# A change to a kernel

A Trainium2 kernel in raw Bass. Each change is traced through the code before it is run; then its result is given, and at the end why.

## The inputs

From the reference program:

~~~python
kernel_name = 'mk_adaln_d1_jaxref_r8_b8add2'
~~~

The reference program's inputs, by name, type and shape:

~~~text
L0_attn_x: float32 [8, 512, 128]
L0_attn_W_in: float32 [256, 128]
L0_attn_conv_w: float32 [128, 3]
L0_attn_W_x: float32 [96, 128]
L0_attn_W_dt: float32 [128, 64]
L0_attn_b_dt: float32 [128]
L0_attn_A_log: float32 [128, 16]
L0_attn_D_param: float32 [128]
L0_attn_W_C: float32 [128, 16]
L0_attn_W_out: float32 [128, 128]
L0_ffn_gate_w: float32 [2, 128]
L0_ffn_w1: float32 [2, 128, 512]
L0_ffn_b1: float32 [2, 512]
L0_ffn_w2: float32 [2, 512, 128]
L0_ffn_b2: float32 [2, 128]
L0_ffn_sw1: float32 [128, 512]
L0_ffn_sb1: float32 [512]
L0_ffn_sw2: float32 [512, 128]
L0_ffn_sb2: float32 [128]
L0_c: float32 [8, 128]
L0_wmod: float32 [128, 768]
~~~

## The kernel

This version passes the check below.

~~~python
from contextlib import ExitStack
import numpy as np
import concourse.bass as bass
from concourse import mybir
FP32 = mybir.dt.float32
ALU = mybir.AluOpType
ACT = mybir.ActivationFunctionType
BATCH, T, D = 8, 512, 128
STATES, RANK, HIDDEN, EXPERTS = 16, 64, 512, 2
NETS = EXPERTS + 1
HCH = HIDDEN // 128
TILES = NETS * HCH
PAIR = 2
GROUPS = STATES // PAIR
ADDS = GROUPS - 1
LN_EPS, DT_EPS, GATE_FLOOR = 1e-5, 1e-5, 0.25
A_RING = 3
BU_RING = 4
S_RING = 4
G_RING = 3
EARLY_TILES = 5
LATE_TILES = TILES - EARLY_TILES
POOL_GROUPS = (0, 3, 6)
DVE_GROUPS = tuple(g for g in range(GROUPS) if g not in POOL_GROUPS)
COLS = {}
_at = 0
for _name, _n in (("conv", 3), ("b_dt", 1), ("a_log", STATES), ("d", 1), ("b1", TILES), ("b2", NETS),
                  ("c", BATCH), ("gate", EXPERTS)):
    COLS[_name] = (_at, _at + _n)
    _at += _n
N_COLS = _at
CHUNKS = T // 128
AHEAD = 2
X_LOADS = [(0, 1), (1, 2), (2, 4), (4, 6), (6, 8)]
XN_BANKS = 3
PE_TAPS = 2
TAPS = 3
DT_RING = 2
def adaln_kernel(nc, x, xT, cols, conv_rows, wsq, wmod, wlow, w1, w2, ident, b_dram, outT):
    ctx = ExitStack()
    with ctx:
        def sb(name, shape, dt=FP32):
            return ctx.enter_context(nc.sbuf_tensor(name, shape, dt))
        def sem(name):
            return ctx.enter_context(nc.semaphore(name))
        cols_sb = sb("cols_sb", [128, N_COLS])
        wsq_sb = sb("wsq_sb", [128, 3 * D + STATES])
        wmod_sb = sb("wmod_sb", [128, 6 * D])
        wlow_sb = sb("wlow_sb", [RANK, 4 * D])
        w1_sb = sb("w1_sb", [128, NETS, HIDDEN])
        w2_sb = sb("w2_sb", [128, NETS, HCH, D])
        ident_sb = sb("ident_sb", [128, 128])
        conv_rep = sb("conv_rep", [128, TAPS, D])
        w_taps = sb("w_taps", [128, TAPS, D])
        cen = sb("cen", [128, 128])
        mean_mat = sb("mean_mat", [128, 128])
        gate_diff = sb("gate_diff", [128, 1])
        gate_rep = sb("gate_rep", [128, 128])
        m_dt = sb("m_dt", [128, D])
        m_c = sb("m_c", [128, D])
        a_pos = sb("a_pos", [128, STATES])
        a_neg = sb("a_neg", [128, STATES])
        b2_sum = sb("b2_sum", [128, 1])
        b2_gb = sb("b2_gb", [128, BATCH])
        c_silu = sb("c_silu", [128, BATCH])
        mod = sb("mod", [128, 6, BATCH])
        g_sign = sb("g_sign", [128, 2, BATCH])
        g_size = sb("g_size", [128, 2, BATCH])
        ones_col = sb("ones_col", [128, 1])
        eps_col = sb("eps_col", [128, 1])
        def col(name, i=0, n=1):
            return cols_sb[:, COLS[name][0] + i:COLS[name][0] + i + n]
        w_xc, w_z, w_out = (wsq_sb[:, k * D:(k + 1) * D] for k in range(3))
        w_b = wsq_sb[:, 3 * D:3 * D + STATES]
        x_res = sb("x_res", [128, BATCH * T])
        xs_all = sb("xs_all", [128, BATCH * T])
        zs_all = sb("zs_all", [128, BATCH * T])
        conv_all, h1_all = xs_all, zs_all
        a_stats = sb("a_stats", [128, BATCH * CHUNKS, 6])
        a_mean = sb("a_mean", [128, BATCH * CHUNKS])
        a_diff = sb("a_diff", [128, BATCH * CHUNKS])
        a_var = sb("a_var", [128, BATCH * CHUNKS])
        a_rstd = sb("a_rstd", [128, BATCH * CHUNKS])
        half_neg = sb("half_neg", [128, BATCH * CHUNKS])
        dt_ring = sb("dt_ring", [128, DT_RING, T])
        dt_log = sb("dt_log", [128, T])
        u_two = sb("u_two", [128, 2, T])
        b_sb = sb("b_sb", [STATES, T])
        b_rep = sb("b_rep", [128, GROUPS, PAIR, T])
        bu_ring = sb("bu_ring", [128, BU_RING, PAIR, T])
        s_ring = sb("s_ring", [128, S_RING, PAIR, T])
        x_tok = s_ring[:].rearrange("p r s t -> p (r s t)").rearrange("p (b c d) -> p b c d", b=BATCH, c=CHUNKS)
        s_acc = sb("s_acc", [128, PAIR, T])
        s_sum = sb("s_sum", [128, T])
        y_sb = sb("y_sb", [128, T])
        x2_two = sb("x2_two", [128, 2, T])
        sq2 = sb("sq2", [128, T])
        rstd_sb = sb("rstd_sb", [128, T])
        x2_norm = sb("x2_norm", [128, T])
        h2 = sb("h2", [128, NETS, T])
        g_ring = sb("g_ring", [128, G_RING, T])
        net_sb = sb("net_sb", [128, T])
        out_sb = sb("out_sb", [128, T])
        bank = ctx.enter_context(nc.psum_tensor("bank", [128, 8, 512], FP32))
        prep = bank[:, 3, :]
        u_ps, b_bank = bank[:, 3, :], bank[0:STATES, 5, :]
        net_out, misc = bank[:, 6, :], bank[:, 7, :]
        ld_cols, ld_wsq, ld_wmod, ld_wlow = sem("ld_cols"), sem("ld_wsq"), sem("ld_wmod"), sem("ld_wlow")
        ld_w1, ld_w2, ld_ident, ld_xT = sem("ld_w1"), sem("ld_w2"), sem("ld_ident"), sem("ld_xT")
        ld_conv, taps_set = sem("ld_conv"), sem("taps_set")
        ld_x = [sem(f"ld_x_{n}") for n in range(len(X_LOADS))]
        cen_set, consts_set, gate_sub, gate_set = sem("cen_set"), sem("consts_set"), sem("gate_sub"), sem("gate_set")
        cond_done, mod_mm, mod_step, mod_done = sem("cond_done"), sem("mod_mm"), sem("mod_step"), sem("mod_done")
        low_mm, low_done, a_exp_done, a_ready = sem("low_mm"), sem("low_done"), sem("a_exp_done"), sem("a_ready")
        stats_done, moments_done, rstd_done = sem("stats_done"), sem("moments_done"), sem("rstd_done")
        xn_done, xnt_mm, h1_done, xc_mm, z_mm = sem("xn_done"), sem("xnt_mm"), sem("h1_done"), sem("xc_mm"), sem("z_mm")
        conv_mid, conv_done, zs_done, xs_done = sem("conv_mid"), sem("conv_done"), sem("zs_done"), sem("xs_done")
        b_mm, b_copied, b_stored, dt_mm = sem("b_mm"), sem("b_copied"), sem("b_stored"), sem("dt_mm")
        b_loaded = [sem(f"b_loaded_{g}") for g in range(GROUPS)]
        dt_abs, dt_relu, dt_exp, dt_ln, dt_done = (sem("dt_abs"), sem("dt_relu"), sem("dt_exp"), sem("dt_ln"),
                                                   sem("dt_done"))
        u_done, u_copied, decay_done, scan_done = sem("u_done"), sem("u_copied"), sem("decay_done"), sem("scan_done")
        bu_dve, bu_pool, added, sum_done = sem("bu_dve"), sem("bu_pool"), sem("added"), sem("sum_done")
        last_added = sem("last_added")
        c_mm, cs_done, y_done, o_mm = sem("c_mm"), sem("cs_done"), sem("y_done"), sem("o_mm")
        attn_done, x2_done, cen2_mm, sq2_done = sem("attn_done"), sem("x2_done"), sem("cen2_mm"), sem("sq2_done")
        var2_mm, ln2_done, rstd2_done = sem("var2_mm"), sem("ln2_done"), sem("rstd2_done")
        xn2_done, h2_done, gate_mm = sem("xn2_done"), sem("h2_done"), sem("gate_mm")
        first_done, second_done = sem("first_done"), sem("second_done")
        hid_mm, hid_done, net_mm, net_scaled = sem("hid_mm"), sem("hid_done"), sem("net_mm"), sem("net_scaled")
        out_done, stored = sem("out_done"), sem("stored")
        LAST = BATCH - 1
        def seq(tile, b):
            return tile[:, b * T:(b + 1) * T]
        def var_bank(j):
            return bank[:, 4 if j < LAST else 0, :]
        def hidden_bank(n):
            return bank[:, 4 + n % 2, :]
        def wait_bu(eng, i, g):
            if g in POOL_GROUPS:
                eng.wait_ge(bu_pool, len(POOL_GROUPS) * i + POOL_GROUPS.index(g) + 1)
            else:
                eng.wait_ge(bu_dve, len(DVE_GROUPS) * i + DVE_GROUPS.index(g) + 1)
        def wait_bu_slot(eng, i, g):
            before = GROUPS * i + g - BU_RING
            if before >= 0:
                eng.wait_ge(scan_done, PAIR * before + PAIR)
        block = ctx.enter_context(nc.Block())
        @block.sync
        def _(sp):
            x_v = x.rearrange("b (c p) d -> p b c d", p=128)
            def load_x(n):
                first, end = X_LOADS[n]
                sp.dma_start(x_tok[:, first:end], x_v[:, first:end]).then_inc(ld_x[n], 16)
            def store_b(p):
                sp.wait_ge(b_copied, p + 1)
                sp.dma_start(b_dram[p], b_sb[:]).then_inc(b_stored, 16)
            def spread_b(p, g):
                if g == 0:
                    sp.wait_ge(b_stored, 16 * (p + 1))
                if p > 0:
                    wait_bu(sp, p - 1, g)
                rows = b_dram[p, PAIR * g:PAIR * g + PAIR, :].partition_broadcast(128)
                sp.dma_start(b_rep[:, g], rows).then_inc(b_loaded[g], 16)
            def store_out(f):
                sp.wait_ge(out_done, f + 1)
                sp.dma_start(outT[:, f * T:(f + 1) * T], out_sb[:]).then_inc(stored, 16)
            load_x(0)
            sp.dma_start(ident_sb[:], ident).then_inc(ld_ident, 16)
            load_x(1)
            sp.dma_start(wsq_sb[:], wsq).then_inc(ld_wsq, 16)
            sp.dma_start(conv_rep[:], conv_rows.partition_broadcast(128)).then_inc(ld_conv, 16)
            load_x(2)
            sp.dma_start(wlow_sb[:], wlow).then_inc(ld_wlow, 16)
            load_x(3)
            load_x(4)
            sp.dma_start(w1_sb[:], w1).then_inc(ld_w1, 16)
            sp.dma_start(w2_sb[:], w2).then_inc(ld_w2, 16)
            sp.dma_start(x_res[:], xT).then_inc(ld_xT, 16)
            store_b(0)
            for g in range(GROUPS):
                spread_b(0, g)
            store_b(1)
            for i in range(BATCH + 2):
                for g in range(GROUPS):
                    if i + 1 < BATCH:
                        spread_b(i + 1, g)
                    if g == 4 and 0 <= i - 2:
                        store_out(i - 2)
                if i + 2 < BATCH:
                    store_b(i + 2)
            sp.wait_ge(stored, 16 * BATCH)
        @block.tensor
        def _(pe):
            def transposes(b):
                pe.wait_ge(xn_done, CHUNKS * (b + 1))
                if b >= XN_BANKS:
                    pe.wait_ge(h1_done, b - XN_BANKS + 1)
                for c in range(CHUNKS):
                    last = nc.tensor.transpose(bank[:, b % XN_BANKS, c * 128:(c + 1) * 128], x_tok[:, b, c], ident_sb[:])
                last.then_inc(xnt_mm, 1)
            def project(b):
                pe.wait_ge(h1_done, b + 1)
                out = bank[:, 4 + b % 2, :]
                if b - 2 >= PE_TAPS:
                    pe.wait_ge(conv_done, 2 * (b - 1 - PE_TAPS))
                elif b >= 2:
                    pe.wait_ge(xs_done, b - 1)
                if b >= PE_TAPS:
                    nc.tensor.matmul(out, w_xc, seq(h1_all, b), start=True, stop=True).then_inc(xc_mm, 1)
                else:
                    if b == 0:
                        pe.wait_ge(taps_set, 1)
                    h1 = seq(h1_all, b)
                    nc.tensor.matmul(out, w_taps[:, 1], h1, start=True, stop=False)
                    nc.tensor.matmul(out[:, 1:T], w_taps[:, 0], h1[:, 0:T - 1], start=False, stop=False)
                    nc.tensor.matmul(out[:, 0:T - 1], w_taps[:, 2], h1[:, 1:T], start=False, stop=True).then_inc(xc_mm, 1)
                if b >= 2:
                    pe.wait_ge(zs_done, b - 1)
                nc.tensor.matmul(bank[:, 6 + b % 2, :], w_z, seq(h1_all, b), start=True, stop=True).then_inc(z_mm, 1)
            pe.wait_ge(ld_wmod, 16)
            pe.wait_ge(cond_done, 1)
            for m in range(6):
                last = nc.tensor.matmul(prep[:, m * BATCH:(m + 1) * BATCH], wmod_sb[:, m * D:(m + 1) * D], c_silu[:],
                                        start=True, stop=True)
            last.then_inc(mod_mm, 1)
            pe.wait_ge(ld_ident, 16)
            for b in range(AHEAD):
                transposes(b)
            pe.wait_ge(ld_wlow, 16)
            nc.tensor.matmul(prep[:, D:2 * D], wlow_sb[:, 0:D], wlow_sb[:, D:2 * D], start=True, stop=True)
            nc.tensor.matmul(prep[:, 2 * D:3 * D], wlow_sb[:, 2 * D:3 * D], wlow_sb[:, 3 * D:4 * D],
                             start=True, stop=True).then_inc(low_mm, 1)
            pe.wait_ge(ld_wsq, 16)
            for b in range(BATCH):
                project(b)
                if b + AHEAD < BATCH:
                    transposes(b + AHEAD)
                if b == 1:
                    pe.wait_ge(mod_step, 1)
                    pe.wait_ge(low_done, 2)
                    pe.wait_ge(xs_done, 1)
                    nc.tensor.matmul(prep[0:STATES], w_b, seq(xs_all, 0), start=True, stop=True).then_inc(b_mm, 1)
                if b == 2:
                    pe.wait_ge(b_copied, 1)
                    nc.tensor.matmul(prep, m_dt[:], seq(xs_all, 0), start=True, stop=True).then_inc(dt_mm, 1)
            pe.wait_ge(ld_w1, 16)
            pe.wait_ge(ld_w2, 16)
            pe.wait_ge(gate_set, 1)
            pe.wait_ge(cen_set, 2)
            pe.wait_ge(conv_done, 2 * (BATCH - PE_TAPS))
            pe.wait_ge(xs_done, BATCH)
            pe.wait_ge(zs_done, BATCH)
            def b_projection(p, f):
                if f >= 0:
                    pe.wait_ge(hid_done, TILES * (f + 1))
                elif p > 1:
                    pe.wait_ge(b_copied, p)
                nc.tensor.matmul(b_bank, w_b, seq(xs_all, p), start=True, stop=True).then_inc(b_mm, 1)
            def dt_projection(p, j):
                if j >= 0:
                    pe.wait_ge(first_done, j + 1)
                elif p > 1:
                    pe.wait_ge(dt_done, p)
                nc.tensor.matmul(misc, m_dt[:], seq(xs_all, p), start=True, stop=True).then_inc(dt_mm, 1)
            def c_projection(j):
                pe.wait_ge(dt_done, min(j + 3, BATCH))
                if j >= 1:
                    pe.wait_ge(first_done, j)
                nc.tensor.matmul(misc, m_c[:], seq(xs_all, j), start=True, stop=True).then_inc(c_mm, 1)
            def out_projection(j):
                pe.wait_ge(y_done, j + 1)
                nc.tensor.matmul(misc, w_out, y_sb[:], start=True, stop=True).then_inc(o_mm, 1)
            def centre2(j):
                pe.wait_ge(x2_done, j + 1)
                nc.tensor.matmul(misc, cen[:], x2_two[:, j % 2], start=True, stop=True).then_inc(cen2_mm, 1)
            def variance2(j):
                pe.wait_ge(sq2_done, j + 1)
                if j == LAST:
                    pe.wait_ge(scan_done, STATES * BATCH)
                elif j > 0:
                    pe.wait_ge(hid_done, TILES * j - 1)
                nc.tensor.matmul(var_bank(j), mean_mat[:], sq2[:], start=True, stop=True).then_inc(var2_mm, 1)
            def gate(j):
                pe.wait_ge(h2_done, j + 1)
                pe.wait_ge(xn2_done, j + 1)
                nc.tensor.matmul(misc, gate_rep[:], h2[:, 0], start=True, stop=True).then_inc(gate_mm, 1)
            def hidden(b, t):
                n = TILES * b + t
                if t == 0:
                    pe.wait_ge(h2_done, b + 1)
                if t == HCH:
                    pe.wait_ge(first_done, b + 1)
                if t == 2 * HCH:
                    pe.wait_ge(second_done, b + 1)
                if n >= 2:
                    pe.wait_ge(hid_done, n - 1)
                if t == 1:
                    pe.wait_ge(b_copied, min(b + 4, BATCH))
                e, m = divmod(t, HCH)
                nc.tensor.matmul(hidden_bank(n), w1_sb[:, e, m * 128:(m + 1) * 128], h2[:, e],
                                 start=True, stop=True).then_inc(hid_mm, 1)
            def output(b, t):
                n = TILES * b + t
                if t == 0 and b > 0:
                    pe.wait_ge(net_scaled, b)
                pe.wait_ge(hid_done, n + 1)
                e, m = divmod(t, HCH)
                nc.tensor.matmul(net_out, w2_sb[:, e, m], g_ring[:, n % G_RING],
                                 start=(t == 0), stop=(t == TILES - 1)).then_inc(net_mm, 1)
            def expert_tile(b, t):
                hidden(b, t)
                if t:
                    output(b, t - 1)
                if t == TILES - 1:
                    output(b, t)
            def last_steps():
                j, f = LAST, LAST - 1
                expert_tile(f, EARLY_TILES)
                expert_tile(f, EARLY_TILES + 1)
                out_projection(j)
                expert_tile(f, EARLY_TILES + 2)
                centre2(j)
                expert_tile(f, EARLY_TILES + 3)
                variance2(j)
                for t in range(EARLY_TILES + 4, TILES - 1):
                    expert_tile(f, t)
                gate(j)
                expert_tile(f, TILES - 1)
                for t in range(TILES):
                    expert_tile(j, t)
            for i in range(BATCH):
                j, f = i - 1, i - 2
                mix, rest = 0 <= j < BATCH, 0 <= f
                for s in range(STATES):
                    if i == 0 and s == 1:
                        b_projection(1, f)
                        dt_projection(1, j)
                    if mix and s == 2:
                        c_projection(j)
                    if mix and s == 5:
                        out_projection(j)
                    if mix and s == 7:
                        centre2(j)
                    if mix and s == 8:
                        variance2(j)
                    if i + 2 < BATCH and s == 8:
                        b_projection(i + 2, f)
                    if rest and s < LATE_TILES:
                        expert_tile(f, EARLY_TILES + s)
                    if mix and s == 11:
                        gate(j)
                    if mix and s >= STATES - EARLY_TILES:
                        expert_tile(j, s - (STATES - EARLY_TILES))
                    if i + 2 < BATCH and s == 13:
                        dt_projection(i + 2, j)
                    if i == LAST and s == 14:
                        c_projection(LAST)
            last_steps()
        @block.scalar
        def _(act):
            act.dma_start(cols_sb[:], cols).then_inc(ld_cols, 16)
            act.dma_start(wmod_sb[:], wmod).then_inc(ld_wmod, 16)
            act.wait_ge(ld_cols, 16)
            nc.scalar.activation(c_silu[:], col("c", 0, BATCH), ACT.Silu).then_inc(cond_done, 1)
            def modulate(b):
                act.wait_ge(xnt_mm, b + 1)
                nc.scalar.activation(seq(h1_all, b), bank[:, b % XN_BANKS, :], ACT.Identity, bias=mod[:, 0, b:b + 1],
                                     scale=mod[:, 1, b:b + 1]).then_inc(h1_done, 1)
            def middle_tap(b):
                act.wait_ge(xc_mm, b + 1)
                nc.scalar.activation(seq(conv_all, b), bank[:, 4 + b % 2, :], ACT.Copy,
                                     scale=col("conv", 1)).then_inc(conv_mid, 1)
            def silu_z(b):
                act.wait_ge(z_mm, b + 1)
                nc.scalar.activation(seq(zs_all, b), bank[:, 6 + b % 2, :], ACT.Silu).then_inc(zs_done, 1)
            def silu_conv(b):
                act.wait_ge(conv_done, 2 * (b - PE_TAPS) + 2)
                nc.scalar.activation(seq(xs_all, b), seq(conv_all, b), ACT.Silu).then_inc(xs_done, 1)
            def silu_xc(b):
                act.wait_ge(xc_mm, b + 1)
                nc.scalar.activation(seq(xs_all, b), bank[:, 4 + b % 2, :], ACT.Silu).then_inc(xs_done, 1)
            def copy_b(p, projected):
                act.wait_ge(b_mm, p + 1)
                if p > 0:
                    act.wait_ge(b_stored, 16 * p)
                nc.scalar.activation(b_sb[:], projected, ACT.Copy).then_inc(b_copied, 1)
            def dt_absolute(p, projected):
                act.wait_ge(dt_mm, p + 1)
                if p > 0:
                    act.wait_ge(dt_done, p)
                nc.scalar.activation(dt_log[:], projected, ACT.Abs, bias=col("b_dt")).then_inc(dt_abs, 1)
            def dt_exponential(p):
                act.wait_ge(dt_abs, p + 1)
                nc.scalar.activation(dt_log[:], dt_log[:], ACT.Exp, scale=-1.0).then_inc(dt_exp, 1)
            def dt_positive(p, projected):
                act.wait_ge(dt_abs, p + 1)
                nc.scalar.activation(projected, projected, ACT.Relu, bias=col("b_dt")).then_inc(dt_relu, 1)
            def dt_logarithm(p):
                act.wait_ge(dt_exp, p + 1)
                nc.scalar.activation(dt_log[:], dt_log[:], ACT.Ln, bias=ones_col[:]).then_inc(dt_ln, 1)
            def copy_u(p):
                act.wait_ge(u_done, p + 1)
                if p > 0:
                    act.wait_ge(bu_dve, len(DVE_GROUPS) * p)
                nc.scalar.activation(u_ps, u_two[:, p % 2], ACT.Copy).then_inc(u_copied, 1)
            def decay(q):
                i, n = divmod(q, STATES)
                if n == 0:
                    act.wait_ge(dt_done, i + 1)
                if q >= A_RING:
                    act.wait_ge(scan_done, q - A_RING + 1)
                nc.scalar.activation(bank[:, q % A_RING, :], dt_ring[:, i % DT_RING], ACT.Exp,
                                     scale=a_neg[:, n:n + 1]).then_inc(decay_done, 1)
            act.wait_ge(mod_done, 1)
            for b in range(AHEAD):
                modulate(b)
            for b in range(BATCH):
                if b > PE_TAPS:
                    silu_conv(b - 1)
                if b < PE_TAPS:
                    silu_xc(b)
                else:
                    middle_tap(b)
                silu_z(b)
                if b + AHEAD < BATCH:
                    modulate(b + AHEAD)
                if b == 2:
                    copy_b(0, prep[0:STATES])
                if b == 3:
                    dt_absolute(0, prep)
                    dt_positive(0, prep)
                    act.wait_ge(consts_set, 3)
                    nc.scalar.preload_act_table_set("natural_log_exp_and_others")
                    dt_exponential(0)
                    nc.scalar.activation(a_pos[:], col("a_log", 0, STATES), ACT.Exp).then_inc(a_exp_done, 1)
                    dt_logarithm(0)
                    act.wait_ge(a_exp_done, 1)
                    nc.scalar.activation(a_neg[:], a_pos[:], ACT.Copy, scale=-1.0).then_inc(a_ready, 1)
                if b == 6:
                    copy_u(0)
            silu_conv(BATCH - 1)
            nc.scalar.preload_act_table_set("natural_log_exp_and_others")
            act.wait_ge(a_ready, 1)
            decay(0)
            decay(1)
            def square2(j):
                act.wait_ge(cen2_mm, j + 1)
                nc.scalar.activation(sq2[:], misc, ACT.Square).then_inc(sq2_done, 1)
            def rstd2(j):
                act.wait_ge(var2_mm, j + 1)
                nc.scalar.activation(var_bank(j), var_bank(j), ACT.Ln, bias=eps_col[:]).then_inc(ln2_done, 1)
                act.wait_ge(ln2_done, j + 1)
                if j > 0:
                    act.wait_ge(xn2_done, j)
                nc.scalar.activation(rstd_sb[:], var_bank(j), ACT.Exp, scale=-0.5).then_inc(rstd2_done, 1)
            def modulate2(j):
                act.wait_ge(xn2_done, j + 1)
                if j > 0:
                    act.wait_ge(hid_mm, TILES * (j - 1) + HCH)
                    act.wait_ge(first_done, j)
                    act.wait_ge(second_done, j)
                nc.scalar.activation(h2[:, 0], x2_norm[:], ACT.Identity, bias=mod[:, 3, j:j + 1],
                                     scale=mod[:, 4, j:j + 1]).then_inc(h2_done, 1)
            def relu(b, t):
                n = TILES * b + t
                act.wait_ge(hid_mm, n + 1)
                if n >= G_RING:
                    act.wait_ge(net_mm, n - G_RING + 1)
                nc.scalar.activation(g_ring[:, n % G_RING], hidden_bank(n), ACT.Relu,
                                     bias=col("b1", t)).then_inc(hid_done, 1)
            def scale_net(f):
                act.wait_ge(net_mm, TILES * f + TILES)
                if f > 0:
                    act.wait_ge(out_done, f)
                nc.scalar.activation(net_sb[:], net_out, ACT.Identity, bias=b2_gb[:, f:f + 1],
                                     scale=mod[:, 5, f:f + 1]).then_inc(net_scaled, 1)
            def last_steps():
                j, f = LAST, LAST - 1
                for t in range(EARLY_TILES, EARLY_TILES + 3):
                    relu(f, t)
                square2(j)
                relu(f, EARLY_TILES + 3)
                rstd2(j)
                for t in range(EARLY_TILES + 4, TILES - 1):
                    relu(f, t)
                modulate2(j)
                relu(f, TILES - 1)
                scale_net(f)
                for t in range(TILES):
                    relu(j, t)
                scale_net(j)
            for i in range(BATCH):
                j, f = i - 1, i - 2
                mix, rest = 0 <= j < BATCH, 0 <= f
                for s in range(STATES):
                    q = STATES * i + s + A_RING - 1
                    if q < STATES * BATCH:
                        decay(q)
                    if i == 0 and s == 2:
                        copy_b(1, b_bank)
                    if i == 0 and s == 3:
                        dt_absolute(1, misc)
                        dt_exponential(1)
                        dt_positive(1, misc)
                        dt_logarithm(1)
                    if rest and s < LATE_TILES:
                        relu(f, EARLY_TILES + s)
                    if mix and s == 7:
                        square2(j)
                    if rest and s == 7:
                        scale_net(f)
                    if mix and s == 9:
                        rstd2(j)
                    if mix and s == 10:
                        modulate2(j)
                    if mix and s >= STATES - EARLY_TILES:
                        relu(j, s - (STATES - EARLY_TILES))
                    if i + 2 < BATCH and s == 10:
                        copy_b(i + 2, b_bank)
                    if i + 1 < BATCH and s == 12:
                        copy_u(i + 1)
                    if i + 2 < BATCH and s == 14:
                        dt_absolute(i + 2, misc)
                    if i + 2 < BATCH and s == 15:
                        dt_exponential(i + 2)
                        dt_positive(i + 2, misc)
                    if 1 <= i and i + 1 < BATCH and s == 0:
                        dt_logarithm(i + 1)
            last_steps()
        @block.vector
        def _(dve):
            nc.vector.memset(ones_col[:], 1.0).then_inc(consts_set, 1)
            nc.vector.memset(eps_col[:], LN_EPS).then_inc(consts_set, 1)
            nc.vector.memset(mean_mat[:], 1.0 / D).then_inc(cen_set, 1)
            nc.vector.memset(half_neg[:], -0.5).then_inc(consts_set, 1)
            dve.wait_ge(ld_ident, 16)
            nc.vector.tensor_scalar(cen[:], ident_sb[:], 1.0 / D, None, ALU.subtract).then_inc(cen_set, 1)
            def statistics(n):
                first, end = X_LOADS[n]
                dve.wait_ge(ld_x[n], 16)
                for b in range(first, end):
                    for c in range(CHUNKS):
                        last = nc.vector.bn_stats(a_stats[:, CHUNKS * b + c], x_tok[:, b, c])
                last.then_inc(stats_done, 1)
                g = slice(CHUNKS * first, CHUNKS * end)
                even, odd = a_stats[:, g, 0:3], a_stats[:, g, 3:6]
                dve.wait_ge(stats_done, n + 1)
                nc.vector.tensor_tensor(a_mean[:, g], even[:, :, 1], odd[:, :, 1], ALU.add)
                nc.vector.tensor_tensor(a_diff[:, g], even[:, :, 1], odd[:, :, 1], ALU.subtract)
                nc.vector.scalar_tensor_tensor(a_var[:, g], even[:, :, 2], D * LN_EPS, odd[:, :, 2],
                                               ALU.add, ALU.add).then_inc(moments_done, 1)
                dve.wait_ge(moments_done, 3 * n + 1)
                nc.vector.tensor_scalar(a_mean[:, g], a_mean[:, g], 0.5, None, ALU.mult)
                nc.vector.scalar_tensor_tensor(a_diff[:, g], a_diff[:, g], 0.25, a_diff[:, g],
                                               ALU.mult, ALU.mult).then_inc(moments_done, 1)
                dve.wait_ge(moments_done, 3 * n + 2)
                nc.vector.scalar_tensor_tensor(a_var[:, g], a_var[:, g], 1.0 / D, a_diff[:, g],
                                               ALU.mult, ALU.add).then_inc(moments_done, 1)
            def normalise(b):
                for n, (first, end) in enumerate(X_LOADS):
                    if first <= b < end:
                        dve.wait_ge(rstd_done, n + 1)
                for c in range(CHUNKS):
                    at = CHUNKS * b + c
                    nc.vector.tensor_scalar(x_tok[:, b, c], x_tok[:, b, c], a_mean[:, at:at + 1],
                                            a_rstd[:, at:at + 1], ALU.subtract, ALU.mult).then_inc(xn_done, 1)
            def convolve(b):
                xc, out = bank[:, 4 + b % 2, :], seq(conv_all, b)
                dve.wait_ge(conv_mid, b - PE_TAPS + 1)
                nc.vector.scalar_tensor_tensor(out[:, 1:T], xc[:, 0:T - 1], col("conv", 0), out[:, 1:T],
                                               ALU.mult, ALU.add).then_inc(conv_done, 1)
                dve.wait_ge(conv_done, 2 * (b - PE_TAPS) + 1)
                nc.vector.scalar_tensor_tensor(out[:, 0:T - 1], xc[:, 1:T], col("conv", 2), out[:, 0:T - 1],
                                               ALU.mult, ALU.add).then_inc(conv_done, 1)
            def modulation():
                dve.wait_ge(mod_mm, 1)
                dve.wait_ge(ld_cols, 16)
                mps = prep[:, 0:6 * BATCH].rearrange("p (m b) -> p m b", b=BATCH)
                nc.vector.tensor_copy(mod[:], mps).then_inc(mod_step, 1)
                nc.vector.tensor_tensor(b2_sum[:], col("b2", 0), col("b2", 1), ALU.add).then_inc(mod_step, 1)
                dve.wait_ge(mod_step, 2)
                gates, scales = mod[:, 2:6:3], mod[:, 1:5:3]
                nc.vector.tensor_scalar(scales, scales, 1.0, None, ALU.add).then_inc(mod_step, 1)
                nc.vector.tensor_scalar(g_sign[:], gates, 0.0, 2.0, ALU.is_ge, ALU.mult).then_inc(mod_step, 1)
                nc.vector.tensor_scalar(g_size[:], gates, -1.0, GATE_FLOOR, ALU.mult, ALU.max).then_inc(mod_step, 1)
                nc.vector.tensor_tensor(b2_sum[:], b2_sum[:], col("b2", 2), ALU.add).then_inc(mod_step, 1)
                dve.wait_ge(mod_step, 6)
                nc.vector.tensor_tensor(g_size[:], gates, g_size[:], ALU.max).then_inc(mod_step, 1)
                dve.wait_ge(mod_step, 7)
                nc.vector.scalar_tensor_tensor(gates, g_sign[:], -1.0, g_size[:], ALU.add, ALU.mult).then_inc(mod_step, 1)
                dve.wait_ge(mod_step, 8)
                nc.vector.tensor_scalar(b2_gb[:], mod[:, 5], b2_sum[:], None, ALU.mult).then_inc(mod_done, 1)
            def low_products():
                dve.wait_ge(low_mm, 1)
                nc.vector.tensor_copy(m_dt[:], prep[:, D:2 * D]).then_inc(low_done, 1)
                nc.vector.tensor_copy(m_c[:], prep[:, 2 * D:3 * D]).then_inc(low_done, 1)
                nc.vector.tensor_tensor(gate_diff[:], col("gate", 0), col("gate", 1), ALU.subtract).then_inc(gate_sub, 1)
                dve.wait_ge(gate_sub, 1)
                nc.vector.tensor_copy(gate_rep[:], gate_diff[:].to_broadcast([128, 128])).then_inc(gate_set, 1)
            def dt_sum(p, projected):
                dve.wait_ge(dt_ln, p + 1)
                dve.wait_ge(dt_relu, p + 1)
                if p >= DT_RING:
                    dve.wait_ge(decay_done, STATES * (p - DT_RING + 1))
                    dve.wait_ge(u_done, p - DT_RING + 1)
                nc.vector.scalar_tensor_tensor(dt_ring[:, p % DT_RING], dt_log[:], DT_EPS, projected,
                                               ALU.add, ALU.add).then_inc(dt_done, 1)
            statistics(0)
            modulation()
            statistics(1)
            normalise(0)
            statistics(2)
            normalise(1)
            low_products()
            normalise(2)
            normalise(3)
            statistics(3)
            normalise(4)
            normalise(5)
            statistics(4)
            normalise(6)
            for b in range(PE_TAPS, BATCH):
                convolve(b)
                if b == PE_TAPS:
                    normalise(7)
                    dt_sum(0, prep)
            def multiply(i, g):
                dve.wait_ge(u_copied, i + 1)
                dve.wait_ge(b_loaded[g], 16 * (i + 1))
                wait_bu_slot(dve, i, g)
                nc.vector.tensor_tensor(bu_ring[:, (GROUPS * i + g) % BU_RING], b_rep[:, g],
                                        u_ps.unsqueeze(1).to_broadcast([128, PAIR, T]), ALU.mult).then_inc(bu_dve, 1)
            def scan(i, n):
                q, g = STATES * i + n, n // PAIR
                group = GROUPS * i + g
                if n % PAIR == 0:
                    wait_bu(dve, i, g)
                    if group >= S_RING:
                        b, k = divmod(group - S_RING, GROUPS)
                        dve.wait_ge(added, ADDS * b + max(k, 1))
                dve.wait_ge(decay_done, q + 1)
                nc.vector.tensor_tensor_scan(s_ring[:, group % S_RING, n % PAIR], bank[:, q % A_RING, :],
                                             bu_ring[:, group % BU_RING, n % PAIR], 0.0,
                                             ALU.mult, ALU.add).then_inc(scan_done, 1)
            def last_sum():
                i, g = LAST, GROUPS - 1
                dve.wait_ge(scan_done, STATES * BATCH)
                dve.wait_ge(added, ADDS * i + g - 1)
                nc.vector.tensor_tensor(s_acc[:], s_acc[:], s_ring[:, (GROUPS * i + g) % S_RING],
                                        ALU.add).then_inc(last_added, 1)
                dve.wait_ge(last_added, 1)
                nc.vector.tensor_tensor(s_sum[:], s_acc[:, 0], s_acc[:, 1], ALU.add).then_inc(sum_done, 1)
            def combine(j):
                dve.wait_ge(c_mm, j + 1)
                dve.wait_ge(sum_done, j + 1)
                nc.vector.tensor_tensor(misc, misc, s_sum[:], ALU.mult).then_inc(cs_done, 1)
                dve.wait_ge(cs_done, j + 1)
                nc.vector.scalar_tensor_tensor(y_sb[:], seq(xs_all, j), col("d"), misc,
                                               ALU.mult, ALU.add).then_inc(y_done, 1)
            def residual1(j):
                dve.wait_ge(o_mm, j + 1)
                nc.vector.scalar_tensor_tensor(misc, misc, mod[:, 2, j:j + 1], seq(zs_all, j),
                                               ALU.mult, ALU.mult).then_inc(attn_done, 1)
                dve.wait_ge(attn_done, j + 1)
                if j >= 2:
                    dve.wait_ge(out_done, j - 1)
                if j == 0:
                    dve.wait_ge(ld_xT, 16)
                nc.vector.tensor_tensor(x2_two[:, j % 2], misc, seq(x_res, j), ALU.add).then_inc(x2_done, 1)
            def normalise2(j):
                dve.wait_ge(rstd2_done, j + 1)
                if j > 0:
                    dve.wait_ge(h2_done, j)
                nc.vector.tensor_tensor(x2_norm[:], misc, rstd_sb[:], ALU.mult).then_inc(xn2_done, 1)
            def mask_first(j):
                dve.wait_ge(gate_mm, j + 1)
                dve.wait_ge(h2_done, j + 1)
                if j > 0:
                    dve.wait_ge(hid_mm, TILES * (j - 1) + 2 * HCH)
                    dve.wait_ge(second_done, j)
                nc.vector.scalar_tensor_tensor(h2[:, 1], misc, 0.0, h2[:, 0], ALU.is_ge, ALU.mult).then_inc(first_done, 1)
            def last_second():
                dve.wait_ge(first_done, BATCH)
                dve.wait_ge(hid_mm, TILES * LAST)
                nc.vector.tensor_tensor(h2[:, 2], h2[:, 0], h2[:, 1], ALU.subtract).then_inc(second_done, 1)
            def last_residual():
                dve.wait_ge(net_scaled, BATCH)
                dve.wait_ge(stored, 16 * LAST)
                nc.vector.tensor_tensor(out_sb[:], net_sb[:], x2_two[:, LAST % 2], ALU.add).then_inc(out_done, 1)
            for i in range(BATCH + 2):
                j, f = i - 1, i - 2
                mix, scanning = 0 <= j < BATCH, i < BATCH
                for s in range(STATES):
                    if scanning and s == 0:
                        multiply(i, 1)
                    if scanning and s == 2:
                        multiply(i, 2)
                    if scanning and s == 5:
                        multiply(i, 4)
                    if scanning and s == 8:
                        multiply(i, 5)
                    if scanning and s == 10:
                        multiply(i, 7)
                    if scanning:
                        scan(i, s)
                    if i + 1 < BATCH and s == (5 if i == 0 else 2):
                        dt_sum(i + 1, misc)
                    if i == BATCH and s == 0:
                        last_sum()
                    if mix and s == 4:
                        combine(j)
                    if mix and s == 6:
                        residual1(j)
                    if mix and s == 10:
                        normalise2(j)
                    if mix and s == 12:
                        mask_first(j)
                        if j == LAST:
                            last_second()
            last_residual()
        @block.gpsimd
        def _(pool):
            def first_rstd(n):
                first, end = X_LOADS[n]
                g = slice(CHUNKS * first, CHUNKS * end)
                pool.wait_ge(moments_done, 3 * n + 3)
                nc.gpsimd.tensor_tensor(a_rstd[:, g], a_var[:, g], half_neg[:, g], ALU.pow).then_inc(rstd_done, 1)
            def multiply(i, g):
                pool.wait_ge(u_done, i + 1)
                pool.wait_ge(b_loaded[g], 16 * (i + 1))
                wait_bu_slot(pool, i, g)
                nc.gpsimd.tensor_tensor(bu_ring[:, (GROUPS * i + g) % BU_RING], b_rep[:, g],
                                        u_two[:, i % 2].unsqueeze(1).to_broadcast([128, PAIR, T]),
                                        ALU.mult).then_inc(bu_pool, 1)
            def make_u(p):
                pool.wait_ge(dt_done, p + 1)
                if p >= 2:
                    pool.wait_ge(u_copied, p - 1)
                    pool.wait_ge(bu_pool, len(POOL_GROUPS) * (p - 1))
                nc.gpsimd.tensor_tensor(u_two[:, p % 2], dt_ring[:, p % DT_RING], seq(xs_all, p), ALU.mult).then_inc(u_done, 1)
            def add(i, g):
                pool.wait_ge(scan_done, STATES * i + PAIR * g + PAIR)
                if g == 1:
                    if i > 0:
                        pool.wait_ge(sum_done, i)
                    first = s_ring[:, (GROUPS * i) % S_RING]
                else:
                    pool.wait_ge(added, ADDS * i + g - 1)
                    first = s_acc[:]
                nc.gpsimd.tensor_tensor(s_acc[:], first, s_ring[:, (GROUPS * i + g) % S_RING], ALU.add).then_inc(added, 1)
            def sum_pair(i):
                pool.wait_ge(added, ADDS * i + ADDS)
                if i > 0:
                    pool.wait_ge(cs_done, i)
                nc.gpsimd.tensor_tensor(s_sum[:], s_acc[:, 0], s_acc[:, 1], ALU.add).then_inc(sum_done, 1)
            def residual2(f):
                pool.wait_ge(net_scaled, f + 1)
                if f > 0:
                    pool.wait_ge(stored, 16 * f)
                nc.gpsimd.tensor_tensor(out_sb[:], net_sb[:], x2_two[:, f % 2], ALU.add).then_inc(out_done, 1)
            def mask_second(j):
                pool.wait_ge(first_done, j + 1)
                if j > 0:
                    pool.wait_ge(hid_mm, TILES * j)
                nc.gpsimd.tensor_tensor(h2[:, 2], h2[:, 0], h2[:, 1], ALU.subtract).then_inc(second_done, 1)
            pool.wait_ge(consts_set, 3)
            for n in range(len(X_LOADS)):
                first_rstd(n)
                if n == 0:
                    pool.wait_ge(ld_conv, 16)
                    pool.wait_ge(ld_wsq, 16)
                    nc.gpsimd.tensor_tensor(w_taps[:], conv_rep[:], w_xc.unsqueeze(1).to_broadcast([128, TAPS, D]),
                                            ALU.mult).then_inc(taps_set, 1)
            pool.wait_ge(xs_done, 1)
            make_u(0)
            multiply(0, 0)
            for i in range(BATCH + 1):
                j, f = i - 1, i - 2
                scanning = i < BATCH
                for s in range(STATES):
                    if s == 0 and scanning and i > 0:
                        add(i - 1, GROUPS - 1)
                        sum_pair(i - 1)
                    if scanning and s == 1:
                        multiply(i, 3)
                    if s == (9 if i == 0 else 3) and i + 1 < BATCH:
                        make_u(i + 1)
                    if scanning and s in (4, 6, 8, 10, 12, 14):
                        add(i, s // 2 - 1)
                    if scanning and s == 7:
                        multiply(i, 6)
                    if 0 <= f < LAST and s == 9:
                        residual2(f)
                    if i + 1 < BATCH and s == 11:
                        multiply(i + 1, 0)
                    if 0 <= j < LAST and s == 14:
                        mask_second(j)
def kernel(**inputs):
    import concourse.bacc as bacc
    from concourse.bass_utils import run_bass_kernel_spmd
    g = {k: np.asarray(v) for k, v in inputs.items()}
    def put(a):
        return np.ascontiguousarray(a)
    x = g["L0_attn_x"]
    w_x = g["L0_attn_W_x"]
    w_c_pad = np.zeros((RANK, 2 * D), np.float32)
    w_c_pad[:STATES, :D] = w_x[RANK + STATES:]
    w_c_pad[:STATES, D:] = g["L0_attn_W_C"].T
    w1 = np.stack([g["L0_ffn_sw1"], *g["L0_ffn_w1"]], 1)
    w2 = np.stack([g["L0_ffn_sw2"], *g["L0_ffn_w2"]], 0)
    b1 = np.stack([g["L0_ffn_sb1"], *g["L0_ffn_b1"]], 0)
    b2 = np.stack([g["L0_ffn_sb2"], *g["L0_ffn_b2"]], 0)
    arrays = {
        "x": x,
        "xT": x.reshape(BATCH * T, D).T,
        "cols": np.concatenate([g["L0_attn_conv_w"], g["L0_attn_b_dt"][:, None], g["L0_attn_A_log"],
                                g["L0_attn_D_param"][:, None], b1.reshape(TILES, 128).T, b2.T, g["L0_c"].T,
                                g["L0_ffn_gate_w"].T], 1),
        "conv_rows": g["L0_attn_conv_w"].T,
        "wsq": np.concatenate([g["L0_attn_W_in"].T, g["L0_attn_W_out"].T, w_x[RANK:RANK + STATES].T], 1),
        "wmod": g["L0_wmod"],
        "wlow": np.concatenate([w_x[:RANK], g["L0_attn_W_dt"].T, w_c_pad], 1),
        "w1": w1,
        "w2": w2.reshape(NETS, HCH, 128, D).transpose(2, 0, 1, 3),
        "ident": np.eye(128, dtype=np.float32),
    }
    nc = bacc.Bacc("TRN2", target_bir_lowering=False, num_devices=1)
    arrays = {f"in_{k}": put(v) for k, v in arrays.items()}
    aps = [nc.dram_tensor(k, v.shape, mybir.dt.from_np(v.dtype), kind="ExternalInput").ap() for k, v in arrays.items()]
    b_dram = nc.dram_tensor("b_dram", (BATCH, STATES, T), FP32).ap()
    outT = nc.dram_tensor("outT", (D, BATCH * T), FP32, kind="ExternalOutput").ap()
    adaln_kernel(nc, *aps, b_dram, outT)
    r = run_bass_kernel_spmd(nc, [arrays], core_ids=[0])
    return put(r.results[0]["outT"].reshape(D, BATCH, T).transpose(1, 2, 0))
~~~

## The check

Each version is built for the chip and then run in the instruction-level simulator with its race detector on. The run must end, and the outputs must be finite and agree with the reference within bounds. A version can fail by a data race, a semaphore race, a deadlock, NaN or inf, wrong values, a read of memory that it has not written, or a refusal by the build. The simulator fills memory that was never written with NaN and refuses most reads of bytes that still belong to an earlier tile.

## Change 1, to the kernel above

~~~diff
--- before.py
+++ after.py
@@ -99,8 +99,7 @@
         x2_norm = sb("x2_norm", [128, T])
         h2 = sb("h2", [128, NETS, T])
         g_ring = sb("g_ring", [128, G_RING, T])
-        net_sb = sb("net_sb", [128, T])
-        out_sb = sb("out_sb", [128, T])
+        net_two = sb("net_two", [128, 2, T])
         bank = ctx.enter_context(nc.psum_tensor("bank", [128, 8, 512], FP32))
         prep = bank[:, 3, :]
         u_ps, b_bank = bank[:, 3, :], bank[0:STATES, 5, :]
@@ -128,7 +127,7 @@
         xn2_done, h2_done, gate_mm = sem("xn2_done"), sem("h2_done"), sem("gate_mm")
         first_done, second_done = sem("first_done"), sem("second_done")
         hid_mm, hid_done, net_mm, net_scaled = sem("hid_mm"), sem("hid_done"), sem("net_mm"), sem("net_scaled")
-        out_done, stored = sem("out_done"), sem("stored")
+        x2_stored, stored = sem("x2_stored"), sem("stored")
         LAST = BATCH - 1
         def seq(tile, b):
             return tile[:, b * T:(b + 1) * T]
@@ -162,9 +161,9 @@
                     wait_bu(sp, p - 1, g)
                 rows = b_dram[p, PAIR * g:PAIR * g + PAIR, :].partition_broadcast(128)
                 sp.dma_start(b_rep[:, g], rows).then_inc(b_loaded[g], 16)
-            def store_out(f):
-                sp.wait_ge(out_done, f + 1)
-                sp.dma_start(outT[:, f * T:(f + 1) * T], out_sb[:]).then_inc(stored, 16)
+            def store_x2(j):
+                sp.wait_ge(x2_done, j + 1)
+                sp.dma_start(outT[:, j * T:(j + 1) * T], x2_two[:, j % 2]).then_inc(x2_stored, 16)
             load_x(0)
             sp.dma_start(ident_sb[:], ident).then_inc(ld_ident, 16)
             load_x(1)
@@ -185,10 +184,11 @@
                 for g in range(GROUPS):
                     if i + 1 < BATCH:
                         spread_b(i + 1, g)
-                    if g == 4 and 0 <= i - 2:
-                        store_out(i - 2)
+                    if g == 4 and 0 <= i - 1 < BATCH:
+                        store_x2(i - 1)
                 if i + 2 < BATCH:
                     store_b(i + 2)
+            sp.wait_ge(x2_stored, 16 * BATCH)
             sp.wait_ge(stored, 16 * BATCH)
         @block.tensor
         def _(pe):
@@ -471,9 +471,9 @@
                                      bias=col("b1", t)).then_inc(hid_done, 1)
             def scale_net(f):
                 act.wait_ge(net_mm, TILES * f + TILES)
-                if f > 0:
-                    act.wait_ge(out_done, f)
-                nc.scalar.activation(net_sb[:], net_out, ACT.Identity, bias=b2_gb[:, f:f + 1],
+                if f >= 2:
+                    act.wait_ge(stored, 16 * (f - 1))
+                nc.scalar.activation(net_two[:, f % 2], net_out, ACT.Identity, bias=b2_gb[:, f:f + 1],
                                      scale=mod[:, 5, f:f + 1]).then_inc(net_scaled, 1)
             def last_steps():
                 j, f = LAST, LAST - 1
@@ -664,7 +664,7 @@
                                                ALU.mult, ALU.mult).then_inc(attn_done, 1)
                 dve.wait_ge(attn_done, j + 1)
                 if j >= 2:
-                    dve.wait_ge(out_done, j - 1)
+                    dve.wait_ge(x2_stored, 16 * (j - 1))
                 if j == 0:
                     dve.wait_ge(ld_xT, 16)
                 nc.vector.tensor_tensor(x2_two[:, j % 2], misc, seq(x_res, j), ALU.add).then_inc(x2_done, 1)
@@ -684,10 +684,6 @@
                 dve.wait_ge(first_done, BATCH)
                 dve.wait_ge(hid_mm, TILES * LAST)
                 nc.vector.tensor_tensor(h2[:, 2], h2[:, 0], h2[:, 1], ALU.subtract).then_inc(second_done, 1)
-            def last_residual():
-                dve.wait_ge(net_scaled, BATCH)
-                dve.wait_ge(stored, 16 * LAST)
-                nc.vector.tensor_tensor(out_sb[:], net_sb[:], x2_two[:, LAST % 2], ALU.add).then_inc(out_done, 1)
             for i in range(BATCH + 2):
                 j, f = i - 1, i - 2
                 mix, scanning = 0 <= j < BATCH, i < BATCH
@@ -718,7 +714,6 @@
                         mask_first(j)
                         if j == LAST:
                             last_second()
-            last_residual()
         @block.gpsimd
         def _(pool):
             def first_rstd(n):
@@ -756,9 +751,8 @@
                 nc.gpsimd.tensor_tensor(s_sum[:], s_acc[:, 0], s_acc[:, 1], ALU.add).then_inc(sum_done, 1)
             def residual2(f):
                 pool.wait_ge(net_scaled, f + 1)
-                if f > 0:
-                    pool.wait_ge(stored, 16 * f)
-                nc.gpsimd.tensor_tensor(out_sb[:], net_sb[:], x2_two[:, f % 2], ALU.add).then_inc(out_done, 1)
+                pool.wait_ge(x2_stored, 16 * (f + 1))
+                pool.dma_start(outT[:, f * T:(f + 1) * T], net_two[:, f % 2], accum_op=ALU.add).then_inc(stored, 16)
             def mask_second(j):
                 pool.wait_ge(first_done, j + 1)
                 if j > 0:
@@ -790,12 +784,13 @@
                         add(i, s // 2 - 1)
                     if scanning and s == 7:
                         multiply(i, 6)
-                    if 0 <= f < LAST and s == 9:
+                    if 0 <= f and s == 9:
                         residual2(f)
                     if i + 1 < BATCH and s == 11:
                         multiply(i + 1, 0)
                     if 0 <= j < LAST and s == 14:
                         mask_second(j)
+            residual2(LAST)
 def kernel(**inputs):
     import concourse.bacc as bacc
     from concourse.bass_utils import run_bass_kernel_spmd
~~~

### Trace

1. The diff, hunk by hunk.
- Buffers: `net_sb` and `out_sb`, [128, T] each, become `net_two` [128, 2, T]. The bytes are unchanged at 4096 per partition.
- Semaphores: `out_done` goes and `x2_stored` comes.
- SP: `store_out` becomes `store_x2(j)`, a plain write of `x2_two[:, j % 2]` to `outT`. It is called at g == 4 with j = i - 1. A final wait on `x2_stored` at 128 is added.
- ACT: `scale_net` writes `net_two[:, f % 2]` and waits `stored` at 16*(f-1) for f >= 2.
- DVE: `residual1(j)` waits `x2_stored` at 16*(j-1) in place of `out_done`. `last_residual` is removed.
- Pool: `residual2(f)` becomes a DMA with `accum_op=ALU.add` from `net_two[:, f % 2]` into `outT`, incrementing `stored`. It runs at i = f+2, s = 9, and `residual2(LAST)` follows the loop.

2. Are the new operands legal? Both DMAs move fp32 between SBUF and DRAM, with no cast. The Trainium skill's DMA page ties accumulate during a DMA to the GpSimd queue, and `pool.dma_start(... accum_op=ALU.add)` is on that queue. Each side has 128 partitions and 512 contiguous values. No destination element is named twice. This closes on placement and shape.

3. Trip counts. `store_x2` has `0 <= i - 1 < BATCH` with i in 0..9, so j = 0..7, eight stores and 128 increments. In Pool's `range(BATCH + 1)`, `0 <= f` gives i = 2..8 and f = 0..6. The added call gives f = 7, so `stored` also reaches 128. Every column block gets one plain write and one accumulate, and both final waits can be met.

4. Can the run hang? At i = 1, SP waits `x2_done` >= 1, from DVE `residual1(0)` at i = 1, s = 6. The `spread_b(2, 5..7)` calls behind it feed only period 2, and `spread_b(2, 0)` for Pool's `multiply(2, 0)` was issued before. In the middle, `residual1(4)` needs `x2_stored` 48, from stores 0..2, the last issued at i = 3, one period before DVE's i = 5 trip reaches j = 3 and two before j = 4. `residual2(4)` needs `net_scaled` 5, and `scale_net(4)` needs `stored` 48, from accumulates 0..2, issued at i = 2, 3, 4. At the end `scale_net(7)` needs `stored` 96, from accumulates 0..5, the last at i = 7; `scale_net(6)` needs 80. None depends on a later instruction of the waiting queue, so no cycle appears.

5. Are the SBUF buffers reused safely if each count means what it seems to? `residual1(2)` overwrites slot 0 after `x2_stored` >= 16, nominally store 0. PE's read in `centre2(0)` precedes `cen2_mm`, `sq2_done`, `var2_mm` and `rstd2_done`, for which DVE waits in `normalise2(0)`, ahead of `residual1(2)`. `scale_net(2)` overwrites `net_two[:, 0]` after `stored` >= 16, nominally accumulate 0. The PSUM read of `net_out` is still released by `net_scaled`, which `output(b, 0)` waits for.

6. Does each count identify its DMA? Take `x2_stored`, starting with store 0. `store_x2(0)` is issued on SP after `x2_done` >= 1. `store_x2(1)` waits only `x2_done` >= 2. `residual1(1)` has no `x2_stored` wait, because `if j >= 2` excludes it. No wait of SP before store 1 names `x2_stored`: the B spreads wait for `b_stored`, `bu_pool` and `bu_dve`, and Pool's first `x2_stored` wait is in `residual2(0)` at i = 2, s = 9. DVE produces `x2_done` = 2 at i = 2, s = 6. `store_b(3)` is issued behind store 0 and awaited before store 1, but nothing like it stands between stores 6 and 7, which may be outstanding together.

7. What does the wait then prove? `residual2(0)` does `pool.wait_ge(x2_stored, 16 * (f + 1))`, which is 16, and `residual1(2)` also waits for 16. At the end `residual2(6)` waits for 112, whose last sixteen can be store 6's, store 7's, or a mixture of engine completions. The skill's DMA page says completion is not FIFO per issuing engine, and that two in-flight DMAs sharing a semaphore can satisfy a count before the earlier has landed. Being on one SP queue does not by itself close it.

8. A late trip: `store_x2(7)` follows `x2_done` >= 8, and `residual1(7)` waited for 96, which covers stores 0..5. Store 6 may still be out. Pool's `residual2(6)` waits for 112, which store 7's increments can help reach. The old code allowed one output store in flight: `store_out(f)` followed `out_done` f+1, whose producer had waited `stored` 16*f. Removing `out_sb` removed that serialisation.

9. Does another chain save it? For store j, the latest completion implied through `scale_net` and `stored` is older still: `stored` 16*(f-1) rests on `residual2(f-2)`, which waited `x2_stored` 16*(f-1). It never reaches store j-1. B traffic uses its own semaphores, and `b_stored` and `b_loaded[g]` stay one at a time. For j = 6 and 7, no printed line orders store j-1's completion before store j's issue.

10. `stored` has the same shape. Accumulate 0 is issued at i = 2. Accumulate 1 follows `net_scaled` 2, and `scale_net(1)` has no `stored` wait. `scale_net(2)` then waits for 16, which either accumulate can meet. At the end `residual2(6)` and `residual2(7)` can overlap likewise; the final 128 is sound, since it needs all of them.

11. Consequences: an ambiguous `x2_stored` could let an accumulate read `outT` before its plain store lands, or an ambiguous `stored` let `net_two` be overwritten while being read. Ordinary timing puts almost a full period between successive stores, so values would probably be right in a run. The DRAM or SBUF hazard is derived from the ambiguous count.

12. Weighing: build, space, trip counts and progress close. One fault is the wait for `x2_stored` at 112 with stores 6 and 7 unordered, repeated in `stored`. The forecast is a semaphore race report; the remaining doubt is whether the detector treats DMAs of one queue as ordered.

Verdict before the run: it fails with a semaphore race (chance of passing: 22 in 100).

### Result

The version failed with a semaphore race.

~~~text
SemaphoreRace: Activation (I-1342) waits for semaphore $186 stored >= 16, which can be met by Pool (I-2759) (incremented it to 16) and also by Pool (I-2805) (incremented it to 32): on hardware the wait may pass after either.
~~~

## Trying a fix

Step 10 found this: Activation (I-1342) is `scale_net(2)` waiting for `stored` 16, and Pool (I-2759) and (I-2805) are `residual2(0)` and `residual2(1)`. Each slot needs its own semaphore, for `stored` and likewise for `x2_stored` (steps 6 to 8), which keeps both slots usable.

~~~diff
--- before.py
+++ after.py
@@ -128,5 +128,6 @@
         first_done, second_done = sem("first_done"), sem("second_done")
         hid_mm, hid_done, net_mm, net_scaled = sem("hid_mm"), sem("hid_done"), sem("net_mm"), sem("net_scaled")
-        x2_stored, stored = sem("x2_stored"), sem("stored")
+        x2_stored = [sem(f"x2_stored_{k}") for k in range(2)]
+        stored = [sem(f"stored_{k}") for k in range(2)]
         LAST = BATCH - 1
         def seq(tile, b):
@@ -164,5 +165,5 @@
             def store_x2(j):
                 sp.wait_ge(x2_done, j + 1)
-                sp.dma_start(outT[:, j * T:(j + 1) * T], x2_two[:, j % 2]).then_inc(x2_stored, 16)
+                sp.dma_start(outT[:, j * T:(j + 1) * T], x2_two[:, j % 2]).then_inc(x2_stored[j % 2], 16)
             load_x(0)
             sp.dma_start(ident_sb[:], ident).then_inc(ld_ident, 16)
@@ -189,6 +190,7 @@
                 if i + 2 < BATCH:
                     store_b(i + 2)
-            sp.wait_ge(x2_stored, 16 * BATCH)
-            sp.wait_ge(stored, 16 * BATCH)
+            for k in range(2):
+                sp.wait_ge(x2_stored[k], 16 * (BATCH // 2))
+                sp.wait_ge(stored[k], 16 * (BATCH // 2))
         @block.tensor
         def _(pe):
@@ -473,5 +475,5 @@
                 act.wait_ge(net_mm, TILES * f + TILES)
                 if f >= 2:
-                    act.wait_ge(stored, 16 * (f - 1))
+                    act.wait_ge(stored[f % 2], 16 * (f // 2))
                 nc.scalar.activation(net_two[:, f % 2], net_out, ACT.Identity, bias=b2_gb[:, f:f + 1],
                                      scale=mod[:, 5, f:f + 1]).then_inc(net_scaled, 1)
@@ -665,5 +667,5 @@
                 dve.wait_ge(attn_done, j + 1)
                 if j >= 2:
-                    dve.wait_ge(x2_stored, 16 * (j - 1))
+                    dve.wait_ge(x2_stored[j % 2], 16 * (j // 2))
                 if j == 0:
                     dve.wait_ge(ld_xT, 16)
@@ -752,6 +754,7 @@
             def residual2(f):
                 pool.wait_ge(net_scaled, f + 1)
-                pool.wait_ge(x2_stored, 16 * (f + 1))
-                pool.dma_start(outT[:, f * T:(f + 1) * T], net_two[:, f % 2], accum_op=ALU.add).then_inc(stored, 16)
+                pool.wait_ge(x2_stored[f % 2], 16 * (f // 2 + 1))
+                pool.dma_start(outT[:, f * T:(f + 1) * T], net_two[:, f % 2],
+                               accum_op=ALU.add).then_inc(stored[f % 2], 16)
             def mask_second(j):
                 pool.wait_ge(first_done, j + 1)
~~~

Store j follows `residual1(j)`, which waits for store j-2; accumulate f follows `scale_net(f)`, which waits for accumulate f-2. Each semaphore therefore has one DMA in flight. Pool's count for store f is also safe, because store f+2 is ordered after store f's increments. Four DMAs per semaphore reach the final 64. Two more semaphores are used. The remaining risk is a hidden fault in the accumulating DMA, which no completed run has yet exercised; it seems small. Chance of passing: 89 in 100.

The patched version passed the check.

The run confirms the patched counts, the build and the finished output, and no hidden fault appeared in the accumulating DMA; the patched version was not run on a chip. The patch cures the fault, since each wait now counts one slot's DMAs. It gives up nothing: DMAs of different slots may still overlap. The `x2_stored` split was not tested alone, so the run does not prove that it was needed.

## Why change 1 failed

A wait for a count proves that a DMA has finished only if no later DMA on that semaphore, outside those that the count takes in, can supply part of the count. The rule comes from the message and from the Trainium skill's DMA page. Before the change, each `out_sb` producer after the first waited for the previous store.

A chip could be harmed: 16 can be a mixture of engine completions from both accumulates, so `scale_net(2)` could overwrite bytes that accumulate 0 still reads.

The trace in hindsight. The forecast was right, and step 10 decided it. Steps 6 to 9 found the same shape in `x2_stored`, at stores 6 and 7.

Step 4 is false in "DVE's i = 5 trip reaches j = 3": with `j = i - 1` that trip has j = 4, and store 2, issued at i = 3, is two periods ahead of it. Its conclusion stands.

Step 12 names the `x2_stored` wait first. The message names `stored` and says nothing of `x2_stored`, so no run confirms that ranking, or a fault in `x2_stored` by itself. The patched version has neither shape. The doubt whether the detector treats DMAs of one queue as ordered is settled for Pool's queue only, and for this case: it does not take the two accumulates' increments of `stored` as ordered.

To carry over. When a change lets DMAs overlap, as two slots in place of one output buffer do here, check for each wait on a shared DMA semaphore whether the next DMA incrementing it can be issued before the awaited one completes. Issue on one queue does not order the increments of two DMAs in flight on one semaphore.
